# A change to a kernel

A Trainium2 kernel in raw Bass. Each change is traced through the code before it is run; then its result is given, and at the end why.

## The inputs

From the reference program:

~~~python
kernel_name = 'mk_xattn_seq_d1_seqx_r2_71ac46'
~~~

The reference program's inputs, by name, type and shape:

~~~text
x: float32 [16, 1024, 512]
ctx_1024: float32 [16, 64, 512]
mask_BxSxS2_ik1: int32 [16, 1024, 64]
L0_xattn_Wq: float32 [512, 1024]
L0_xattn_bq: float32 [1024]
L0_xattn_Wk: float32 [512, 1024]
L0_xattn_bk: float32 [1024]
L0_xattn_Wv: float32 [512, 1024]
L0_xattn_bv: float32 [1024]
L0_xattn_Wo: float32 [1024, 512]
L0_xattn_bo: float32 [512]
L0_xattn_gamma: float32 [512]
L0_xattn_beta: float32 [512]
~~~

## The kernel

This version passes the check below. Parts that the changes do not touch are left out, as marked.

~~~python
from contextlib import ExitStack
import concourse.bass as bass
from concourse import mybir
F32 = mybir.dt.float32
F16 = mybir.dt.float16
BF16 = mybir.dt.bfloat16
I32 = mybir.dt.int32
ALU = mybir.AluOpType
ACT = mybir.ActivationFunctionType
AX = mybir.AxisListType
P = 128
B, T, D = 16, 1024, 512
H, DK, NK = 16, 64, 64
HD = H * DK
HK = H * NK
DC = D // P
NP = HD // P
GB = 2
NG = B // GB
TT = 512
UB = T // TT
UNITS = GB * UB
NU = B * UB
TB = TT // P
KC = GB * NK
GT = NP * DC // 2
UT = NP * GB
QU = 4
FT = GT + UT
SBANKS, GBANKS, OBANKS, RBANKS = 2, 4, 4, 3
EARLY = NP // 2
W_SCALE, CTX_SCALE, X_SCALE = 64.0, 4.0, 4.0
K_SCALE, G_SCALE = 8.0, 16.0
V_SCALE, U_SCALE, P_SCALE = 32.0, 64.0, 1024.0
MASKED = -1.0e30
TINY, LN_EPS = 1e-15, 1e-5
COPIES = 3
def build(nc, xT, x, ctxT, maskT, wk, wqT, wv, wo, bk, bq, bv, bo, gamma, beta,
          sel_sum_d, sel_bc_d, part_d, out):
    scores_d = nc.dram_tensor("scores", (NU - UB, P, NP * TT), F32, kind="Internal").ap()
    u_d = nc.dram_tensor("u_halves", (B, P, NP * 2 * D), F16, kind="Internal").ap()
    with ExitStack() as ctx:
        def sb(name, shape, dt=F32, scope=ctx):
            return scope.enter_context(nc.sbuf_tensor(name, shape, dt))
        s32 = sb("s32", [P, 2, NP, TT])
        sel_sum, sel_bc = sb("sel_sum", [P, NP // 2, 32]), sb("sel_bc", [P, NP, 2, P], BF16)
        least = sb("least", [P, 1])
        score_max, key_max, neg_max = sb("score_max", [P, 1]), sb("key_max", [P, 1]), sb("neg_max", [P, 1])
        scores_phase(nc, xT, ctxT, maskT, wk, wqT, wv, wo, bk, bq, bv, sel_bc_d, scores_d, u_d,
                     s32, sel_bc, score_max, least)
        output_phase(nc, x, scores_d, u_d, bo, gamma, beta, sel_sum_d, part_d, out,
                     s32, sel_sum, sel_bc, score_max, least, key_max, neg_max)
def split_product(pe, out, lhs, rhs, first, last):
    (lhs_hi, lhs_lo), (rhs_hi, rhs_lo) = lhs, rhs
    pe.matmul(out, lhs_hi, rhs_hi, start=first, stop=False)
    pe.matmul(out, lhs_hi, rhs_lo, start=False, stop=False)
    return pe.matmul(out, lhs_lo, rhs_hi, start=False, stop=last)
def add_product(pe, out, lhs, rhs):
    (lhs_hi, lhs_lo), (rhs_hi, rhs_lo) = lhs, rhs
    pe.matmul(out, lhs_hi, rhs_hi, start=False, stop=False, skip_group_check=True)
    pe.matmul(out, lhs_hi, rhs_lo, start=False, stop=False, skip_group_check=True)
    return pe.matmul(out, lhs_lo, rhs_hi, start=False, stop=False, skip_group_check=True)
def project_heads(pe, banks, w_hi, w_lo, ctx_hi, ctx_lo, ready, pairs=range(NP)):
    for p in pairs:
        o = banks[p // 4][:, (p % 4) * KC:(p % 4 + 1) * KC]
        cols = slice(p * P, (p + 1) * P)
        for c in range(DC):
            mm = split_product(pe, o, (w_hi[:, c, cols], w_lo[:, c, cols]),
                               (ctx_hi[:, c, :], ctx_lo[:, c, :]), c == 0, c == DC - 1)
        if p % 4 == 3:
            mm.then_inc(ready, 1)
def rows_of(h):
    return slice(h * DK, (h + 1) * DK)
def of_head(kv, h, rows):
    return kv[rows_of(rows), :, :, h, :].rearrange("r p b k -> r (p b) k")
def projected(kv32, h):
    return kv32[rows_of(h), :, :].rearrange("r p (b k) -> r (p b) k", b=GB)
def split_heads(dve, kv_lo, kv_hi, kv32, scale, done):
    for h in range(2):
        dve.scalar_tensor_tensor(of_head(kv_lo, h, h), projected(kv32, h), scale, of_head(kv_hi, h, h),
                                 ALU.mult, ALU.subtract).then_inc(done, 1)
def fold_head_outputs(pe, bank, kv_hi, kv_lo, wo2, p, b):
    for k, half in enumerate((kv_hi, kv_lo)):
        for h in range(2):
            mm = pe.matmul(bank[rows_of(h), :], half[:, p, b, h, :], wo2[:, p, h, :],
                           start=(k == 0), stop=(k == 1), skip_group_check=True)
    return mm
def scores_phase(nc, xT, ctxT, maskT, wk, wqT, wv, wo, bk, bq, bv, sel_bc_d, scores_d, u_d,
                 s32, sel_bc, score_max, least):
    with ExitStack() as ctx:
        def sb(name, shape, dt=F32):
            return ctx.enter_context(nc.sbuf_tensor(name, shape, dt))
        def sem(name):
            return ctx.enter_context(nc.semaphore(name))
        def bank(name):
            return ctx.enter_context(nc.psum_tensor(name, [P, 512], F32))
# ... lines 97 to 134 left out
        def chunk(i):
            return weights[i // 4][i % 4]
        def weight_parts(i):
            c, w32_i = i % 4, staging(i)
            if i // 4 in (0, 2):
                hi, lo = (wk_hi, wk_lo) if i < 4 else (wv_hi, wv_lo)
                yield hi[:, c, :], lo[:, c, :], w32_i
            else:
                w2 = wq2 if i < 8 else wo2
                for h in range(2):
                    yield (*(w2[rows_of(rows), 2 * c:2 * c + 2, h, :] for rows in (h, 1 - h)),
                           w32_i[rows_of(h), :].rearrange("r (p d) -> r p d", p=2))
        def staging(i):
            if i < 8:
                return s32[:, i // 4, 2 * (i % 4):2 * (i % 4) + 2, :].rearrange("r p t -> r (p t)")
            return w32[:, i % 2, :]
        def w_loaded(i):
            return (w_in[i], 16) if i < 8 else (staged_in[i % 2], 16 * ((i - 8) // 2 + 1))
        split_behind = [{0: 8, 1: 9, 2: 10, 3: 11, 5: 12, 7: 13}, {1: 14, 3: 15}]
        quad_behind = [{}, {6: 0}, {1: 1, 4: 2, 7: 3}, {}]
        def u_tile(g, q, j):
            return g * FT + GT + QU * q + j, QU * q + j
        def u_half(q, j, half):
            return u_out[:, q % 2, j // 2, j % 2, half, :]
        block = ctx.enter_context(nc.Block())
        @block.sync
        def _(sp):
            def load_weight(i):
                if i >= 10:
                    sp.wait_ge(w_lo_done, i - 1)
                sp.dma_start(staging(i), chunk(i)).then_inc(w_loaded(i)[0], 16)
            def load_sel():
                sp.wait_ge(w_lo_done, 16)
                for i in range(2):
                    sp.dma_start(w32[:, i, :], sel_bc_d[i]).then_inc(w_loaded(16 + i)[0], 16)
            def load_ctx(g):
                sp.dma_start(ctx32[:, :, :], ctxT[:, :, bass.ds(g * KC, KC)].rearrange("c p k -> p c k"))\
                  .then_inc(ctx_in, 16)
            def load_x(n, b, u):
                sp.wait_ge(x_lo_done, n + 1)
                sp.dma_start(x32[:, u % 2, :, :],
                             xT[bass.ds(b, 1), :, :, (u % 2) * TT:(u % 2 + 1) * TT]
                             .rearrange("a c p t -> p (a c) t")).then_inc(x_in[u % 2], 16)
            def load_mask(b):
                sp.wait_ge(mask_ready, b + 1)
                for h in range(2):
                    sp.dma_start(mask32[h * NK:(h + 1) * NK, :],
                                 maskT[bass.ds(b, 1), :, :].rearrange("a k t -> (a k) t")).then_inc(mask_in, 16)
            def store_scores(n, u):
                sp.wait_ge(s_masked, (n + 2) * NP)
                sp.dma_start(scores_d[bass.ds(n, 1), :, :].rearrange("a p n -> p (a n)"),
                             s32[:, u % 2, :, :].rearrange("r p t -> r (p t)")).then_inc(s_stored[u % 2], 16)
            def store_u(g, q):
                for b in range(GB):
                    sp.wait_ge(f_lo_done, g * FT + GT + QU * q + 2 * (b + 1) + GBANKS)
                    sp.dma_start(u_d[bass.ds(g * GB + b, 1), :, 4 * q * D:4 * (q + 1) * D].rearrange("a p n -> p (a n)"),
                                 u_out[:, q % 2, b, :, :, :].rearrange("r p k d -> r (p k d)"))\
                      .then_inc(u_stored[q % 2], 16)
# ... lines 193 to 195 left out
            for half, w in enumerate((bk, bv)):
                sp.dma_start(bkv[:, half, :], w).then_inc(small_in, 16)
            sp.dma_start(bq32[:, :], bq).then_inc(small_in, 16)
            for i in range(8):
# ... lines 200 to 203 left out
            def group(g, first, last):
                if first:
                    load_weight(8)
                    load_weight(9)
                load_mask(g * GB + 1)
                if not last:
                    sp.wait_ge(ctx_lo_done, g + 1)
                    load_ctx(g + 1)
                for u in range(UNITS):
                    if not (last and u >= UNITS - 2):
                        load_x(g * UNITS + u + 2, g * GB + (u + 2) // UB, u)
                    if u == 2 and not last:
                        load_mask(g * GB + 2)
                    for i in {0: range(10, 14), 1: range(14, 16)}.get(u, ()) if first else ():
                        load_weight(i)
                    if first and u == 2:
                        load_sel()
                    if u == 1:
                        store_u(g, 0)
                    if u == 2:
                        store_u(g, 1)
                        store_u(g, 2)
                    if not (last and u >= UNITS - UB):
                        store_scores(g * UNITS + u, u)
                    if u == 2:
                        store_u(g, 3)
# ... lines 230 to 237 left out
        def _(pe):
            pe.sem_inc(s_summed, 2 * NP)
            def project_keys(g):
                pe.wait_ge(ctx_lo_done, g + 1)
                pe.wait_ge(kv32_done, 2 * g * NP)
                project_heads(pe, ps_k, wk_hi, wk_lo, ctx_hi, ctx_lo, kv_summed)
            def project_values(g, first):
                pe.wait_ge(c_ready, g + 1)
                if first:
                    pe.wait_ge(w_lo_done, 12)
                project_heads(pe, ps_k, wv_hi, wv_lo, ctx_hi, ctx_lo, kv_summed)
            def bias(g, pairs):
                for p in pairs:
                    for b in range(GB):
                        o = ps_k[0][:, 2 * (GB * p + b):2 * (GB * p + b) + 2]
                        for k, half in enumerate((kv_hi, kv_lo)):
                            mm = pe.matmul(o, half[:, p, b, :, :].rearrange("r h k -> r (h k)"), bq2[:, p, :],
                                           start=(k == 0), stop=(k == 1))
                if p == NP - 1:
                    mm.then_inc(c_summed, 1)
            def fold_q(g, p):
                if p == 0:
                    pe.wait_ge(kv_hi_done, 8 * g + 4)
                    pe.wait_ge(kv_lo_done, 4 * g + 2)
                for i in (2 * p, 2 * p + 1):
# ... lines 263 to 265 left out
                    for j in range(2):
                        cols = slice((2 * dp + j) * P, (2 * dp + j + 1) * P)
                        for h in range(2):
                            for k, half in enumerate((kv_hi, kv_lo)):
                                mm = pe.matmul(tile[:, j, :, h, :], wq2[:, p, h, cols], half[:, p, :, h, :],
                                               start=(k == 0), stop=(k == 1))
                    mm.then_inc(f_summed, 1)
            def fold_o(g, q, first):
                if q == 0:
                    pe.wait_ge(kv_hi_done, 8 * g + 8)
                    pe.wait_ge(kv_lo_done, 4 * g + 4)
                if first:
                    pe.wait_ge(w_lo_done, 13 + q)
                for j in range(QU):
                    i, f = u_tile(g, q, j)
                    pe.wait_ge(f_lo_done, i + 1)
                    fold_head_outputs(pe, ps_f[f % GBANKS], kv_hi, kv_lo, wo2, 2 * q + j % 2, j // 2)\
                        .then_inc(f_summed, 1)
            def scores(g, u, first):
                n, b = g * UNITS + u, u // UB
                pe.wait_ge(x_lo_done, n + 3)
                for p in range(NP):
                    if u == 0 and p < NP - EARLY:
                        fold_q(g, EARLY + p)
                    if u == 0:
                        pe.wait_ge(f_lo_done, g * FT + 2 * p + 2 + GBANKS)
                    pe.wait_ge(s_out, n * NP + p + 1)
                    for c in range(DC):
                        mm = split_product(pe, ps_s[p % SBANKS][:, :],
                                           (g_hi[:, p, c, b, :], g_lo[:, p, c, b, :]),
                                           (x_hi[:, u % 2, c, :], x_lo[:, u % 2, c, :]), c == 0, c == DC - 1)
                    mm.then_inc(s_summed, 1)
                    if p in quad_behind[u]:
                        fold_o(g, quad_behind[u][p], first)
            def group(g, first, last):
                for p in range(EARLY):
                    fold_q(g, p)
                    bias(g, (2 * p, 2 * p + 1))
                for u in range(UNITS):
                    scores(g, u, first)
                    if u == 0:
                        project_values(g, first)
                    if u == 2 and not last:
                        project_keys(g + 1)
# ... lines 310 to 319 left out
        def _(act):
            act.sem_inc(s_out, SBANKS)
            def split_weight(i):
                act.wait_ge(*w_loaded(i))
                for hi, _, w in weight_parts(i):
                    rounded = act.activation(hi, w, ACT.Copy, scale=W_SCALE)
                rounded.then_inc(w_hi_done, 1)
            def split_ctx(g):
                act.wait_ge(ctx_in, 16 * (g + 1))
                if not (isinstance(g, int) and g == 0):
                    act.wait_ge(kv_summed, 4 * g)
                act.activation(ctx_hi[:, :, :], ctx32[:, :, :], ACT.Copy, scale=CTX_SCALE).then_inc(ctx_hi_done, 1)
            def round_x(g, u):
                act.wait_ge(x_in[u % 2], g * (8 * UNITS) + 16 * (u // 2 + 1))
                act.wait_ge(s_summed, (g * UNITS + u + 1) * NP)
                act.activation(x_hi[:, u % 2, :, :], x32[:, u % 2, :, :], ACT.Copy, scale=X_SCALE)\
                   .then_inc(x_hi_done, 1)
            def kv_out(i, half):
                if not (isinstance(i, int) and i == 0):
                    act.wait_ge(kv_lo_done, 2 * i)
                for p in range(NP):
                    if p % 4 == 0:
                        act.wait_ge(kv_summed, 2 * i + p // 4 + 1)
                    act.activation(kv32[:, p, :], ps_k[p // 4][:, (p % 4) * KC:(p % 4 + 1) * KC], ACT.Identity,
                                   bias=bkv[:, half, p:p + 1], scale=1 / (W_SCALE * CTX_SCALE)).then_inc(kv32_done, 1)
            def round_kv(i, scale, other):
                if not other:
                    act.wait_ge(kv32_done, NP * (i + 1))
                for h in range(2):
                    rows = 1 - h if other else h
                    act.activation(of_head(kv_hi, h, rows), projected(kv32, h), ACT.Copy, scale=scale)\
                       .then_inc(kv_hi_done, 1)
            def round_g(g, p):
                if p == 0:
                    act.wait_ge(s_summed, (g * UNITS + 2) * NP)
                for i in (2 * p, 2 * p + 1):
                    dp = i % 2
                    act.wait_ge(f_summed, g * FT + i + 1)
                    act.activation(g_hi[:, p, 2 * dp:2 * dp + 2, :, :].rearrange("r c b k -> r (c b k)"),
                                   ps_f[i % GBANKS][:, :], ACT.Copy, scale=G_SCALE / (W_SCALE * K_SCALE))\
                       .then_inc(f_hi_done, 1)
            def round_u(g, q, first):
                if not (first and q < 2):
                    act.wait_ge(u_stored[q % 2], 32 * (2 * g + q // 2))
                for j in range(QU):
                    i, f = u_tile(g, q, j)
                    act.wait_ge(f_summed, i + 1)
                    act.activation(u_half(q, j, 0), ps_f[f % GBANKS][:, :], ACT.Copy,
                                   scale=U_SCALE / (W_SCALE * V_SCALE)).then_inc(f_hi_done, 1)
            def copy_sel(i):
                act.wait_ge(*w_loaded(16 + i))
                act.activation(sel_bc[:, 4 * i:4 * i + 4, :, :].rearrange("r p t k -> r (p t k)"),
                               w32[:, i, :], ACT.Copy)
            def scores_out(g, u, first, last):
# ... lines 374 to 384 left out
                for p in range(NP):
# ... lines 386 to 389 left out
                    act.activation(s32[:, u % 2, p, :], ps_s[p % SBANKS][:, :], ACT.Identity, bias=c_bias[:, k:k + 1],
                                   scale=1 / (G_SCALE * X_SCALE)).then_inc(s_out, 1)
                    if u == 1 and p < 2:
                        round_kv(2 * g + 1, V_SCALE, p == 1)
# ... lines 394 to 405 left out
            def group(g, first, last):
                for p in range(EARLY):
                    round_g(g, p)
                for u in range(UNITS):
                    scores_out(g, u, first, last)
# ... lines 411 to 426 left out
        def _(dve):
# ... lines 428 to 436 left out
            def split_weight(i):
                dve.wait_ge(w_hi_done, i + 1)
                for hi, lo, w in weight_parts(i):
                    split = dve.scalar_tensor_tensor(lo, w, W_SCALE, hi, ALU.mult, ALU.subtract)
                split.then_inc(w_lo_done, 1)
            def split_ctx(g):
                dve.wait_ge(ctx_hi_done, g + 1)
                dve.scalar_tensor_tensor(ctx_lo[:, :, :], ctx32[:, :, :], CTX_SCALE, ctx_hi[:, :, :],
                                         ALU.mult, ALU.subtract).then_inc(ctx_lo_done, 1)
            def split_x(g, u):
                dve.wait_ge(x_hi_done, g * UNITS + u + 1)
                dve.scalar_tensor_tensor(x_lo[:, u % 2, :, :], x32[:, u % 2, :, :], X_SCALE, x_hi[:, u % 2, :, :],
                                         ALU.mult, ALU.subtract).then_inc(x_lo_done, 1)
            def split_kv(i, scale):
                dve.wait_ge(kv_hi_done, 4 * i + 2)
                split_heads(dve, kv_lo, kv_hi, kv32, scale, kv_lo_done)
            def split_g(g, p):
                for i in (2 * p, 2 * p + 1):
                    dp = i % 2
                    at = lambda a: a[:, p, 2 * dp:2 * dp + 2, :, :].rearrange("r c b k -> r (c b k)")
                    dve.wait_ge(f_hi_done, g * FT + i + 1)
                    dve.scalar_tensor_tensor(at(g_lo), ps_f[i % GBANKS][:, :], G_SCALE / (W_SCALE * K_SCALE), at(g_hi),
                                             ALU.mult, ALU.subtract).then_inc(f_lo_done, 1)
            def split_u(g, q):
                for j in range(QU):
                    i, f = u_tile(g, q, j)
                    dve.wait_ge(f_hi_done, i + 1)
                    dve.scalar_tensor_tensor(u_half(q, j, 1), ps_f[f % GBANKS][:, :], U_SCALE / (W_SCALE * V_SCALE),
                                             u_half(q, j, 0), ALU.mult, ALU.subtract).then_inc(f_lo_done, 1)
            def bias(g):
                dve.wait_ge(c_summed, g + 1)
                dve.wait_ge(s_out, g * UNITS * NP + SBANKS)
                for h in range(2):
                    c = ps_k[0][rows_of(h), 0:2 * NP * GB].rearrange("r (n h) -> r n h", h=2)[:, :, h]
                    scaled = dve.tensor_scalar(c_bias[rows_of(h), :], c, 1 / (W_SCALE * K_SCALE), None, ALU.mult)
                scaled.then_inc(c_ready, 1)
            def mask(g, j):
                b = g * GB + j
                dve.wait_ge(mask_in, 32 * (b + 1))
                dve.tensor_scalar(mask_add[:, j % GB, :], mask32[:, :], -MASKED, MASKED, ALU.mult, ALU.add)\
                   .then_inc(mask_ready, 1)
                dve.wait_ge(mask_ready, b + 2)
                dve.tensor_reduce(mask_min[:, :], mask_add[:, j % GB, :], axis=AX.X, op=ALU.min).then_inc(least_steps, 1)
                dve.wait_ge(least_steps, 2 * b + 2)
                dve.tensor_tensor(least[:, :], least[:, :], mask_min[:, :], ALU.min).then_inc(least_steps, 1)
            def raise_max(k, p):
                dve.wait_ge(s_masked, k + NP)
                dve.wait_ge(max_steps, k + 2)
                dve.tensor_tensor(score_max[:, :], score_max[:, :], tile_max[:, (p + 1) % 2:(p + 1) % 2 + 1],
                                  ALU.max).then_inc(max_steps, 1)
            def mask_scores(g, u, first, last):
                n, j, t0 = g * UNITS + u, u // UB, (u % UB) * TT
                for p in range(NP):
                    if u == 0 and p < NP - EARLY:
                        split_g(g, EARLY + p)
                    dve.wait_ge(s_out, n * NP + p + 1 + SBANKS)
                    raise_max(n * NP + p, p)
                    dve.tensor_tensor_reduce(s32[:, u % 2, p, :], s32[:, u % 2, p, :], mask_add[:, j, t0:t0 + TT],
# ... lines 495 to 510 left out
            def group(g, first, last):
                for p in range(EARLY):
                    split_g(g, p)
                bias(g)
                for u in range(UNITS):
                    mask_scores(g, u, first, last)
            split_ctx(0)
            dve.wait_ge(bq_done, 2)
            for h in range(2):
                dve.scalar_tensor_tensor(bq2[rows_of(1 - h), :, h], bq32[rows_of(h), :], W_SCALE,
                                         bq2[rows_of(h), :, h], ALU.mult, ALU.subtract).then_inc(bq_done, 1)
            dve.wait_ge(zeroed, 1)
            for i in range(8):
# ... lines 524 to 526 left out
            mask(0, 0)
            group(0, True, False)
            with dve.Fori(1, NG - 1) as g:
                group(g, False, False)
            group(NG - 1, False, True)
            raise_max(NU * NP, NP)
def output_phase(nc, x, scores_d, u_d, bo, gamma, beta, sel_sum_d, part_d, out,
                 s32, sel_sum, sel_bc, score_max, least, key_max, neg_max):
    HT = TT // 2
    with ExitStack() as ctx:
        def sb(name, shape, dt=F32):
            return ctx.enter_context(nc.sbuf_tensor(name, shape, dt))
        def sem(name):
            return ctx.enter_context(nc.semaphore(name))
        def bank(name):
            return ctx.enter_context(nc.psum_tensor(name, [P, 512], F32))
        u2 = sb("u2", [P, 2, NP, 2, D], F16)
        p_hi, p_lo = sb("p_hi", [P, 2, NP, TT], F16), sb("p_lo", [P, 2, NP, TT], F16)
        y32 = sb("y32", [P, UNITS, TB, D])
        gamma_b, beta_b, bo_b = sb("gamma_b", [P, D]), sb("beta_b", [P, D]), sb("bo_b", [P, D])
        part = sb("part", [P, 2])
        den = sb("den", [P, HT])
        r_hi, r_mid, r_all = sb("r_hi", [P, HT], BF16), sb("r_mid", [P, HT], BF16), sb("r_all", [P, 2, HT], BF16)
        stats, mean_var = sb("stats", [P, TB, 6]), sb("mean_var", [P, TB, 2])
        var_eps, rstd, shift = sb("var_eps", [P, TB]), sb("rstd", [P, TB]), sb("shift", [P, TB])
        minus_half, ln_eps = sb("minus_half", [P, 1]), sb("ln_eps", [P, 1])
        ps_sum = bank("ps_sum")
        r32, rest = ps_sum[:, HT:2 * HT], ps_sum[:, 0:HT]
        ps_bc = [bank(f"ps_bc{i}") for i in range(RBANKS)]
        ps_o = [bank(f"ps_o{i}") for i in range(OBANKS)]
        sum_in, affine_in, consts_done = sem("sum_in"), sem("affine_in"), sem("consts_done")
        key_max_done, max_local, max_global, max_done = (sem(n) for n in (
            "key_max_done", "max_local", "max_global", "max_done"))
        s_in = [sem(f"s_in{i}") for i in range(2)]
        u_in = [sem(f"u_in{i}") for i in range(2)]
        x_in = [sem(f"xres_in{i}") for i in range(UNITS)]
        exp_done, e_summed = sem("exp_done"), sem("e_summed")
        den_done, r_done, r_hi_done = sem("den_done"), sem("r_done"), sem("r_hi_done")
        rest_done, r_mid_done, r_all_done = sem("rest_done"), sem("r_mid_done"), sem("r_all_done")
        r_spread, p_scaled = sem("r_spread"), sem("p_scaled")
        p_hi_done, p_lo_done = sem("p_hi_done"), sem("p_lo_done")
        o_written = sem("o_written")
        o_summed, y_added, mean_done = sem("o_summed"), sem("y_added"), sem("mean_done")
        eps_added, rstd_done, shift_done = sem("eps_added"), sem("rstd_done"), sem("shift_done")
        normed, scaled, shifted, bo_filled = sem("normed"), sem("scaled"), sem("shifted"), sem("bo_filled")
        y_stored = [sem(f"y_stored{i}") for i in range(UNITS)]
        spread_at = {(0, 2): 0, (0, 5): 1, (1, 0): 2, (1, 3): 3, (1, 6): 4, (2, 1): 5, (2, 4): 6, (2, 7): 7}
        sums_at = (1, 7)
        def tokens(a, b, u):
            t0 = (u % UB) * TT
            return a[bass.ds(b, 1), t0:t0 + TT, :].rearrange("a (n p) d -> p (a n) d", p=P)
        block = ctx.enter_context(nc.Block())
        @block.sync
        def _(sp):
            def load_scores(n, u):
                sp.wait_ge(p_scaled, (n - 1) * NP)
                sp.dma_start(s32[:, u % 2, :, :].rearrange("r p t -> r (p t)"),
                             scores_d[bass.ds(n - UB, 1), :, :].rearrange("a p n -> p (a n)"))\
                  .then_inc(s_in[u % 2], 16)
            def load_x(g, u):
                s = u % UNITS
                sp.wait_ge(y_stored[s], 16 * g + 16 * (u // UNITS) + 16)
                sp.dma_start(y32[:, s, :, :], tokens(x, g * GB + u // UB, u)).then_inc(x_in[s], 16)
            def load_u(half, place):
                sp.dma_start(u2[:, half, :, :, :].rearrange("r p k d -> r (p k d)"),
                             u_d[bass.ds(place, 1), :, :].rearrange("a p n -> p (a n)")).then_inc(u_in[half], 16)
            def store_y(g, u):
                sp.wait_ge(shifted, (g * UNITS + u + 1) * TB)
                sp.dma_start(tokens(out, g * GB + u // UB, u % UNITS), y32[:, u % UNITS, :, :])\
                  .then_inc(y_stored[u % UNITS], 16)
            for i in range(UNITS):
                sp.sem_inc(y_stored[i], 16)
            sp.dma_start(sel_sum[:, :, :], sel_sum_d).then_inc(sum_in, 16)
            sp.dma_start(part[:, :], part_d).then_inc(sum_in, 16)
            load_u(0, B - 1)
            for to, of in ((gamma_b, gamma), (beta_b, beta), (bo_b, bo)):
                sp.dma_start(to[:, :], of.rearrange("(a d) -> a d", a=1).to_broadcast([P, D])).then_inc(affine_in, 16)
            load_x(0, 0)
            load_x(0, 1)
            def group(g, first, last):
                for u in range(UNITS):
                    if not (last and u >= UNITS - 2):
                        load_scores(g * UNITS + u + 2, u)
                        load_x(g, u + 2)
                    if u % UB == 0 and not (last and u == UB):
                        if not (first and u == 0):
                            sp.wait_ge(o_summed, (g * UNITS + u) * TB + 2 * TB)
                        load_u(1 - u // UB, g * GB + u // UB)
                    if not (first and u == 0):
                        store_y(g, u - 1)
            group(0, True, False)
            with sp.Fori(1, NG - 1) as g:
                group(g, False, False)
            group(NG - 1, False, True)
            for t in range(TB):
                sp.wait_ge(shifted, NU * TB - TB + t + 1)
                sp.dma_start(tokens(out, B - 1, UNITS - 1)[:, t, :], y32[:, UNITS - 1, t, :])\
                  .then_inc(y_stored[UNITS - 1], 16)
            for i in range(UNITS - 1):
                sp.wait_ge(y_stored[i], 16 + 16 * NG)
            sp.wait_ge(y_stored[UNITS - 1], 16 + 16 * (NG - 1 + TB))
        @block.tensor
        def _(pe):
            pe.sem_inc(o_summed, 2 * TB)
            def sums(n, s):
                if not (isinstance(n, int) and n == 0):
                    pe.wait_ge(r_all_done, n)
                for i in range(4):
                    if i % 2 == 0:
                        pe.wait_ge(exp_done, 2 * n + i // 2 + 1)
                    for q in range(4):
                        th, p = q // 2, 4 * (q % 2) + i
                        mm = pe.matmul(ps_sum[32 * q:32 * q + 32, 0:HT], sel_sum[:, i, :],
                                       s32[:, s, p, th * HT:(th + 1) * HT],
                                       start=(i == 0), stop=(i == 3), skip_group_check=True)
                mm.then_inc(e_summed, 1)
            def spread(n, s, p):
                if p == 0:
                    pe.wait_ge(r_all_done, n + 1)
                pe.wait_ge(p_lo_done, n * NP + (p + 1 if p >= RBANKS else (2, 3, 1)[p]))
                for th in range(2):
                    mm = pe.matmul(ps_bc[p % RBANKS][:, th * HT:(th + 1) * HT], sel_bc[:, p, th, :], r_all[:, s, :],
                                   start=True, stop=True)
                mm.then_inc(r_spread, 1)
            def unit(g, u, last):
                n, s, b = g * UNITS + u, u % 2, u // UB
                more, more2 = not (last and u == UNITS - 1), not (last and u >= UNITS - 2)
                if u % UB == 0:
                    pe.wait_ge(u_in[b], 16 * g + 16)
                for t in range(TB):
                    pe.wait_ge(bo_filled, n * TB + t + 1)
                    for p in range(NP):
                        if more and (t, p) in spread_at:
                            spread(n + 1, 1 - s, spread_at[t, p])
                        if more2 and (t, p) == sums_at:
                            sums(n + 2, s)
                        if t == 0:
                            pe.wait_ge(p_lo_done, n * NP + p + 1 + RBANKS)
                        cols = slice(t * P, (t + 1) * P)
                        mm = add_product(pe, ps_o[t % OBANKS][:, :], (p_hi[:, s, p, cols], p_lo[:, s, p, cols]),
                                         (u2[:, b, p, 0, :], u2[:, b, p, 1, :]))
                    mm.then_inc(o_summed, 1)
            def group(g, last):
                for u in range(UNITS):
                    unit(g, u, last)
            for o in ps_o:
                mm = pe.matmul(o[:, :], sel_bc[:, 0, 0, :], sel_bc[:, 0:2, :, :].rearrange("r p t k -> r (p t k)"),
                               start=True, stop=True)
            mm.then_inc(o_written, 1)
            pe.wait_ge(sum_in, 32)
            sums(0, 0)
            for p in range(NP):
                spread(0, 0, p)
            sums(1, 1)
            with pe.Fori(0, NG - 1) as g:
                group(g, False)
            group(NG - 1, True)
        @block.scalar
        def _(act):
            def exps(n, u, half):
                if not isinstance(n, int) or n >= UB:
                    act.wait_ge(s_in[u % 2], 8 * n - 8 * (u % 2))
                e = s32[:, u % 2, :, :].rearrange("r (a b) t -> r a b t", a=2)[:, :, 2 * half:2 * half + 2, :]
                act.activation(e, e, ACT.Exp, bias=neg_max[:, 0:1]).then_inc(exp_done, 1)
            def r_first(n):
                act.wait_ge(r_done, n + 1)
                act.activation(r_hi[:, :], r32, ACT.Copy).then_inc(r_hi_done, 1)
            def r_second(n):
                act.wait_ge(rest_done, n + 1)
                act.activation(r_mid[:, :], rest, ACT.Copy).then_inc(r_mid_done, 1)
            def round_p(n, s, p):
                if p == 0:
                    act.wait_ge(o_summed, TB * n + TB)
                act.wait_ge(p_scaled, n * NP + p + 1)
                act.activation(p_hi[:, s, p, :], ps_bc[p % RBANKS][:, :], ACT.Copy).then_inc(p_hi_done, 1)
            def fill(n, t):
                act.wait_ge(y_added, n * TB + t + 1)
                act.activation(ps_o[t % OBANKS][:, :], bo_b[:, :], ACT.Copy, scale=P_SCALE * U_SCALE).then_inc(bo_filled, 1)
            def norm(g, u, t):
                act.wait_ge(shift_done, (g * UNITS + u) * TB + t + 1)
                y = y32[:, u, t, :]
                act.activation(y, y, ACT.Identity, bias=shift[:, t:t + 1], scale=rstd[:, t:t + 1]).then_inc(normed, 1)
            def group(g, last):
                for u in range(UNITS):
                    n, s = g * UNITS + u, (u + 1) % 2
                    more, more2 = not (last and u == UNITS - 1), not (last and u >= UNITS - 2)
                    halves = lambda *ps: [round_p(n + 1, s, p) for p in ps] if more else None
                    halves(0, 1)
                    if more2:
                        exps(n + 2, u, 0)
                    halves(2)
                    if more2:
                        exps(n + 2, u, 1)
                    halves(3)
                    if more:
                        fill(n + 1, 0)
                    norm(g, u, 0)
                    halves(4, 5)
                    if more2:
                        r_first(n + 2)
                    if more:
                        fill(n + 1, 1)
                    norm(g, u, 1)
                    halves(6)
                    if more2:
                        r_second(n + 2)
                    halves(7)
                    if more:
                        fill(n + 1, 2)
                    norm(g, u, 2)
                    if more:
                        fill(n + 1, 3)
                    norm(g, u, 3)
            act.wait_ge(max_done, 1)
            exps(0, 0, 0)
            exps(0, 0, 1)
            exps(1, 1, 0)
            exps(1, 1, 1)
            r_first(0)
            r_second(0)
            act.wait_ge(affine_in, 48)
            act.wait_ge(o_written, 1)
            for p in range(NP):
                round_p(0, 0, p)
                if p % 2 == 1:
                    fill(0, p // 2)
            r_first(1)
            r_second(1)
            with act.Fori(0, NG - 1) as g:
                group(g, False)
            group(NG - 1, True)
        @block.vector
        def _(dve):
            dve.sem_inc(p_lo_done, RBANKS)
            dve.sem_inc(y_added, OBANKS)
            def invert(n):
                dve.wait_ge(e_summed, n + 1)
                dve.tensor_scalar(den[:, :], ps_sum[:, 0:HT], TINY, None, ALU.add).then_inc(den_done, 1)
                dve.wait_ge(den_done, n + 1)
                dve.reciprocal(r32, den[:, :]).then_inc(r_done, 1)
            def second_part(n):
                dve.wait_ge(r_hi_done, n + 1)
                dve.scalar_tensor_tensor(rest, r_hi[:, :], part[:, 0:1], r32, ALU.mult, ALU.add)\
                   .then_inc(rest_done, 1)
            def third_part(n, s):
                dve.wait_ge(r_mid_done, n + 1)
                if not (isinstance(n, int) and n < 2):
                    dve.wait_ge(r_spread, (n - 1) * NP)
                dve.scalar_tensor_tensor(r_all[:, s, :], r_mid[:, :], part[:, 1:2], rest, ALU.mult, ALU.add)\
                   .then_inc(r_all_done, 1)
            def scale_p(n, s, p):
                dve.wait_ge(r_spread, n * NP + p + 1)
                spread = ps_bc[p % RBANKS][:, :]
                dve.tensor_tensor(spread, s32[:, s, p, :], spread, ALU.mult).then_inc(p_scaled, 1)
            def split_p(n, s, p):
                dve.wait_ge(p_hi_done, n * NP + p + 1)
                dve.tensor_tensor(p_lo[:, s, p, :], ps_bc[p % RBANKS][:, :], p_hi[:, s, p, :], ALU.subtract)\
                   .then_inc(p_lo_done, 1)
            def residual(g, u, t):
                n = g * UNITS + u
                k = n * TB + t
                if t == 0:
                    dve.wait_ge(x_in[u], 16 * g + 16)
                dve.wait_ge(o_summed, k + 1 + 2 * TB)
                y = y32[:, u, t, :]
                dve.scalar_tensor_tensor(y, ps_o[t % OBANKS][:, :], 1 / (P_SCALE * U_SCALE), y, ALU.mult, ALU.add)\
                   .then_inc(y_added, 1)
                dve.wait_ge(y_added, k + 1 + OBANKS)
                dve.bn_stats(stats[:, t, :], y)
                dve.drain()
                dve.bn_aggr(mean_var[:, t, :], stats[:, t, :]).then_inc(mean_done, 1)
            def shift_of(g, u, t):
                k = (g * UNITS + u) * TB + t + 1
                dve.wait_ge(rstd_done, k)
                dve.tensor_scalar(shift[:, t:t + 1], mean_var[:, t, 0:1], rstd[:, t:t + 1], -1.0, ALU.mult, ALU.mult)\
                   .then_inc(shift_done, 1)
            def group(g, last):
                for u in range(UNITS):
                    n, s = g * UNITS + u + 1, (u + 1) % 2
                    more, more2 = not (last and u == UNITS - 1), not (last and u >= UNITS - 2)
                    scale = lambda p: scale_p(n, s, p) if more else None
                    split = lambda p: split_p(n, s, p) if more else None
                    scale(0)
                    scale(1)
                    split(0)
                    scale(2)
                    split(1)
                    residual(g, u, 0)
                    scale(3)
                    split(2)
                    shift_of(g, u, 0)
                    scale(4)
                    split(3)
                    if more2:
                        invert(n + 1)
                    residual(g, u, 1)
                    scale(5)
                    split(4)
                    shift_of(g, u, 1)
                    scale(6)
                    split(5)
                    if more2:
                        second_part(n + 1)
                    scale(7)
                    split(6)
                    residual(g, u, 2)
                    if more2:
                        third_part(n + 1, 1 - s)
                    split(7)
                    shift_of(g, u, 2)
                    residual(g, u, 3)
                    shift_of(g, u, 3)
            dve.tensor_scalar(key_max[:, :], least[:, :], -1.0, MASKED, ALU.mult, ALU.add).then_inc(key_max_done, 1)
            dve.wait_ge(key_max_done, 1)
            dve.tensor_tensor(score_max[:, :], score_max[:, :], key_max[:, :], ALU.max).then_inc(max_local, 1)
            dve.wait_ge(max_global, 1)
            dve.tensor_scalar(neg_max[:, :], key_max[:, :], -1.0, None, ALU.mult).then_inc(max_done, 1)
            dve.wait_ge(sum_in, 32)
            invert(0)
            second_part(0)
            third_part(0, 0)
            for p in range(NP):
                scale_p(0, 0, p)
                if p > 0:
                    split_p(0, 0, p - 1)
            split_p(0, 0, NP - 1)
            invert(1)
            second_part(1)
            third_part(1, 1)
            with dve.Fori(0, NG - 1) as g:
                group(g, False)
            group(NG - 1, True)
        @block.gpsimd
        def _(pool):
            pool.wait_ge(max_local, 1)
            pool.partition_all_reduce(key_max[:, :], score_max[:, :], P, bass.bass_isa.ReduceOp.max)\
                .then_inc(max_global, 1)
            pool.memset(minus_half[:, :], -0.5).then_inc(consts_done, 1)
            pool.memset(ln_eps[:, :], LN_EPS).then_inc(consts_done, 1)
            pool.wait_ge(consts_done, 2)
            pool.wait_ge(affine_in, 48)
            def inv_std(g, u, t):
                k = (g * UNITS + u) * TB + t + 1
                pool.wait_ge(mean_done, k)
                pool.tensor_tensor(var_eps[:, t:t + 1], mean_var[:, t, 1:2], ln_eps[:, :], ALU.add)\
                    .then_inc(eps_added, 1)
                pool.wait_ge(eps_added, k)
                pool.tensor_tensor(rstd[:, t:t + 1], var_eps[:, t:t + 1], minus_half[:, :], ALU.pow)\
                    .then_inc(rstd_done, 1)
            def affine(g, u, t):
                k = (g * UNITS + u) * TB + t + 1
                y = y32[:, u, t, :]
                pool.wait_ge(normed, k)
                pool.tensor_tensor(y, y, gamma_b[:, :], ALU.mult).then_inc(scaled, 1)
                pool.wait_ge(scaled, k)
                pool.tensor_tensor(y, y, beta_b[:, :], ALU.add).then_inc(shifted, 1)
            def group(g):
                for u in range(UNITS):
                    for t in range(TB):
                        inv_std(g, u, t)
                        affine(g, u, t)
            with pool.Fori(0, NG) as g:
                group(g)
def kernel(**inputs):
# ... lines 891 to 894 left out
    def columns(v):
        return v.reshape(-1, P).T
    sel_sum = np.zeros((P, NP // 2, 32), np.float32)
    sel_bc = np.zeros((P, NP, 2, P), np.float32)
# ... lines 899 to 925 left out
    for name, v in arrays.items():
        arrays[name] = v = np.ascontiguousarray(v)
        aps[name] = nc.dram_tensor(name + "_in", v.shape, mybir.dt.from_np(v.dtype), kind="ExternalInput").ap()
    out = nc.dram_tensor("out", (B, T, D), F32, kind="ExternalOutput").ap()
# ... lines 930 to 934 left out
~~~

## The check

Each version is built for the chip and then run in the instruction-level simulator with its race detector on. The run must end, and the outputs must be finite and agree with the reference within bounds. A version can fail by a data race, a semaphore race, a deadlock, NaN or inf, wrong values, a read of memory that it has not written, or a refusal by the build. The simulator fills memory that was never written with NaN and refuses most reads of bytes that still belong to an earlier tile.

## Change 1, to the kernel above

~~~diff
--- before.py
+++ after.py
@@ -27,7 +27,7 @@
 UT = NP * GB
 QU = 4
 FT = GT + UT
-SBANKS, GBANKS, OBANKS, RBANKS = 2, 4, 4, 3
+SBANKS, GBANKS, OBANKS, RBANKS = 2, 4, 3, 4
 EARLY = NP // 2
 W_SCALE, CTX_SCALE, X_SCALE = 64.0, 4.0, 4.0
 K_SCALE, G_SCALE = 8.0, 16.0
@@ -570,8 +570,14 @@
         eps_added, rstd_done, shift_done = sem("eps_added"), sem("rstd_done"), sem("shift_done")
         normed, scaled, shifted, bo_filled = sem("normed"), sem("scaled"), sem("shifted"), sem("bo_filled")
         y_stored = [sem(f"y_stored{i}") for i in range(UNITS)]
-        spread_at = {(0, 2): 0, (0, 5): 1, (1, 0): 2, (1, 3): 3, (1, 6): 4, (2, 1): 5, (2, 4): 6, (2, 7): 7}
-        sums_at = (1, 7)
+        spread_at = {(0, 2): 0, (2, 0): 1}
+        sums_at = (1, 5)
+        order = (0, 4, 1, 5, 2, 6, 3, 7)
+        def o_bank(u, t):
+            k = u * TB + t
+            return ps_o[1 if k == UNITS * TB - 1 else k % OBANKS]
+        def o_since(u, t):
+            return {0: 4, 1: 2, 2: 4, UNITS * TB - 1: 2}.get((u * TB + t) % (UNITS * TB), OBANKS)
         def tokens(a, b, u):
             t0 = (u % UB) * TT
             return a[bass.ds(b, 1), t0:t0 + TT, :].rearrange("a (n p) d -> p (a n) d", p=P)
@@ -640,14 +646,17 @@
                                        s32[:, s, p, th * HT:(th + 1) * HT],
                                        start=(i == 0), stop=(i == 3), skip_group_check=True)
                 mm.then_inc(e_summed, 1)
-            def spread(n, s, p):
-                if p == 0:
+            def spread(n, s, half):
+                if half == 0:
                     pe.wait_ge(r_all_done, n + 1)
-                pe.wait_ge(p_lo_done, n * NP + (p + 1 if p >= RBANKS else (2, 3, 1)[p]))
-                for th in range(2):
-                    mm = pe.matmul(ps_bc[p % RBANKS][:, th * HT:(th + 1) * HT], sel_bc[:, p, th, :], r_all[:, s, :],
-                                   start=True, stop=True)
-                mm.then_inc(r_spread, 1)
+                pe.wait_ge(p_lo_done, n * NP + half * RBANKS + RBANKS)
+                for j in range(RBANKS):
+                    p = order[half * RBANKS + j]
+                    for th in range(2):
+                        q = 2 * th + p // 4
+                        mm = pe.matmul(ps_bc[j][:, th * HT:(th + 1) * HT], sel_bc[32 * q:32 * q + 32, p, th, :],
+                                       r_all[32 * q:32 * q + 32, s, :], start=True, stop=True, skip_group_check=True)
+                mm.then_inc(r_spread, RBANKS)
             def unit(g, u, last):
                 n, s, b = g * UNITS + u, u % 2, u // UB
                 more, more2 = not (last and u == UNITS - 1), not (last and u >= UNITS - 2)
@@ -655,15 +664,15 @@
                     pe.wait_ge(u_in[b], 16 * g + 16)
                 for t in range(TB):
                     pe.wait_ge(bo_filled, n * TB + t + 1)
-                    for p in range(NP):
-                        if more and (t, p) in spread_at:
-                            spread(n + 1, 1 - s, spread_at[t, p])
-                        if more2 and (t, p) == sums_at:
+                    for i, p in enumerate(order):
+                        if more2 and (t, i) == sums_at:
                             sums(n + 2, s)
+                        if more and (t, i) in spread_at:
+                            spread(n + 1, 1 - s, spread_at[t, i])
                         if t == 0:
-                            pe.wait_ge(p_lo_done, n * NP + p + 1 + RBANKS)
+                            pe.wait_ge(p_lo_done, n * NP + i + 1 + RBANKS)
                         cols = slice(t * P, (t + 1) * P)
-                        mm = add_product(pe, ps_o[t % OBANKS][:, :], (p_hi[:, s, p, cols], p_lo[:, s, p, cols]),
+                        mm = add_product(pe, o_bank(u, t)[:, :], (p_hi[:, s, p, cols], p_lo[:, s, p, cols]),
                                          (u2[:, b, p, 0, :], u2[:, b, p, 1, :]))
                     mm.then_inc(o_summed, 1)
             def group(g, last):
@@ -675,8 +684,8 @@
             mm.then_inc(o_written, 1)
             pe.wait_ge(sum_in, 32)
             sums(0, 0)
-            for p in range(NP):
-                spread(0, 0, p)
+            for half in range(2):
+                spread(0, 0, half)
             sums(1, 1)
             with pe.Fori(0, NG - 1) as g:
                 group(g, False)
@@ -694,14 +703,14 @@
             def r_second(n):
                 act.wait_ge(rest_done, n + 1)
                 act.activation(r_mid[:, :], rest, ACT.Copy).then_inc(r_mid_done, 1)
-            def round_p(n, s, p):
-                if p == 0:
+            def round_p(n, s, i):
+                if i == 0:
                     act.wait_ge(o_summed, TB * n + TB)
-                act.wait_ge(p_scaled, n * NP + p + 1)
-                act.activation(p_hi[:, s, p, :], ps_bc[p % RBANKS][:, :], ACT.Copy).then_inc(p_hi_done, 1)
-            def fill(n, t):
-                act.wait_ge(y_added, n * TB + t + 1)
-                act.activation(ps_o[t % OBANKS][:, :], bo_b[:, :], ACT.Copy, scale=P_SCALE * U_SCALE).then_inc(bo_filled, 1)
+                act.wait_ge(p_scaled, n * NP + i + 1)
+                act.activation(p_hi[:, s, order[i], :], ps_bc[i % RBANKS][:, :], ACT.Copy).then_inc(p_hi_done, 1)
+            def fill(n, u, t):
+                act.wait_ge(y_added, n * TB + t + 1 + TB - o_since(u % UNITS, t))
+                act.activation(o_bank(u % UNITS, t)[:, :], bo_b[:, :], ACT.Copy, scale=P_SCALE * U_SCALE).then_inc(bo_filled, 1)
             def norm(g, u, t):
                 act.wait_ge(shift_done, (g * UNITS + u) * TB + t + 1)
                 y = y32[:, u, t, :]
@@ -719,23 +728,23 @@
                         exps(n + 2, u, 1)
                     halves(3)
                     if more:
-                        fill(n + 1, 0)
+                        fill(n + 1, u + 1, 0)
                     norm(g, u, 0)
                     halves(4, 5)
                     if more2:
                         r_first(n + 2)
                     if more:
-                        fill(n + 1, 1)
+                        fill(n + 1, u + 1, 1)
                     norm(g, u, 1)
                     halves(6)
                     if more2:
                         r_second(n + 2)
                     halves(7)
                     if more:
-                        fill(n + 1, 2)
+                        fill(n + 1, u + 1, 2)
                     norm(g, u, 2)
                     if more:
-                        fill(n + 1, 3)
+                        fill(n + 1, u + 1, 3)
                     norm(g, u, 3)
             act.wait_ge(max_done, 1)
             exps(0, 0, 0)
@@ -749,7 +758,7 @@
             for p in range(NP):
                 round_p(0, 0, p)
                 if p % 2 == 1:
-                    fill(0, p // 2)
+                    fill(0, 0, p // 2)
             r_first(1)
             r_second(1)
             with act.Fori(0, NG - 1) as g:
@@ -758,7 +767,7 @@
         @block.vector
         def _(dve):
             dve.sem_inc(p_lo_done, RBANKS)
-            dve.sem_inc(y_added, OBANKS)
+            dve.sem_inc(y_added, TB)
             def invert(n):
                 dve.wait_ge(e_summed, n + 1)
                 dve.tensor_scalar(den[:, :], ps_sum[:, 0:HT], TINY, None, ALU.add).then_inc(den_done, 1)
@@ -774,13 +783,14 @@
                     dve.wait_ge(r_spread, (n - 1) * NP)
                 dve.scalar_tensor_tensor(r_all[:, s, :], r_mid[:, :], part[:, 1:2], rest, ALU.mult, ALU.add)\
                    .then_inc(r_all_done, 1)
-            def scale_p(n, s, p):
-                dve.wait_ge(r_spread, n * NP + p + 1)
-                spread = ps_bc[p % RBANKS][:, :]
-                dve.tensor_tensor(spread, s32[:, s, p, :], spread, ALU.mult).then_inc(p_scaled, 1)
-            def split_p(n, s, p):
-                dve.wait_ge(p_hi_done, n * NP + p + 1)
-                dve.tensor_tensor(p_lo[:, s, p, :], ps_bc[p % RBANKS][:, :], p_hi[:, s, p, :], ALU.subtract)\
+            def scale_p(n, s, i):
+                dve.wait_ge(r_spread, n * NP + i + 1)
+                spread = ps_bc[i % RBANKS][:, :]
+                dve.tensor_tensor(spread, s32[:, s, order[i], :], spread, ALU.mult).then_inc(p_scaled, 1)
+            def split_p(n, s, i):
+                dve.wait_ge(p_hi_done, n * NP + i + 1)
+                p = order[i]
+                dve.tensor_tensor(p_lo[:, s, p, :], ps_bc[i % RBANKS][:, :], p_hi[:, s, p, :], ALU.subtract)\
                    .then_inc(p_lo_done, 1)
             def residual(g, u, t):
                 n = g * UNITS + u
@@ -789,9 +799,9 @@
                     dve.wait_ge(x_in[u], 16 * g + 16)
                 dve.wait_ge(o_summed, k + 1 + 2 * TB)
                 y = y32[:, u, t, :]
-                dve.scalar_tensor_tensor(y, ps_o[t % OBANKS][:, :], 1 / (P_SCALE * U_SCALE), y, ALU.mult, ALU.add)\
+                dve.scalar_tensor_tensor(y, o_bank(u, t)[:, :], 1 / (P_SCALE * U_SCALE), y, ALU.mult, ALU.add)\
                    .then_inc(y_added, 1)
-                dve.wait_ge(y_added, k + 1 + OBANKS)
+                dve.wait_ge(y_added, k + 1 + TB)
                 dve.bn_stats(stats[:, t, :], y)
                 dve.drain()
                 dve.bn_aggr(mean_var[:, t, :], stats[:, t, :]).then_inc(mean_done, 1)
@@ -811,28 +821,28 @@
                     split(0)
                     scale(2)
                     split(1)
-                    residual(g, u, 0)
                     scale(3)
                     split(2)
+                    residual(g, u, 0)
+                    split(3)
                     shift_of(g, u, 0)
-                    scale(4)
-                    split(3)
                     if more2:
                         invert(n + 1)
+                    scale(4)
+                    scale(5)
                     residual(g, u, 1)
-                    scale(5)
                     split(4)
-                    shift_of(g, u, 1)
+                    if more2:
+                        second_part(n + 1)
                     scale(6)
                     split(5)
-                    if more2:
-                        second_part(n + 1)
                     scale(7)
                     split(6)
-                    residual(g, u, 2)
+                    shift_of(g, u, 1)
                     if more2:
                         third_part(n + 1, 1 - s)
                     split(7)
+                    residual(g, u, 2)
                     shift_of(g, u, 2)
                     residual(g, u, 3)
                     shift_of(g, u, 3)
~~~

### Trace

1. The hunks in order.
 - Constants: `OBANKS` 4→3, `RBANKS` 3→4. These size `ps_o` and `ps_bc`, and also some semaphore seeds.
 - `spread_at`, `sums_at`, `order`, `o_bank`, `o_since`: new schedule tables and a bank map.
 - `spread`: works by halves, on 32-row slices of `sel_bc` and `r_all`, with banks `ps_bc[j]`, and increments `r_spread` by 4.
 - `unit`: head pairs follow `order`; output bank is `o_bank(u, t)`; `p_lo_done` waits follow position i.
 - PE prologue: two half spreads.
 - `round_p`, `fill`: position indexing; `fill` waits on `y_added` with a distance.
 - ACT group and prologue: `fill` takes u.
 - DVE: `y_added` seed becomes `TB`; `scale_p` and `split_p` use `order[i]`; `residual` uses `o_bank` and `TB`; the DVE group is reordered.

2. PSUM space. `ps_sum` is 1 bank, `ps_bc` is 4, `ps_o` is 3, which makes 8 banks of 2 KiB. The Trainium skill's PSUM page gives 8 banks per partition, so they fit.

3. Is the bank map consistent with `o_since`? For k = 0..15 the banks are 0,1,2,0,1,2,0,1,2,0,1,2,0,1,2, and then 1 for k=15.
 - k=0 of the next group reuses bank 0, last used at k=12: distance 4, table 4.
 - k=1 reuses bank 1, last used at k=15: distance 2, table 2.
 - k=2 reuses bank 2, last used at k=14: distance 4, table 4.
 - k=15 reuses bank 1 from k=13: distance 2, table 2.
 - All others have distance 3, the default `OBANKS`.
 The distances are right.

4. Does the `fill` wait match them? `y_added` is seeded with 4 and gains 1 per residual, so after residual K it is K+5. The fill of tile k waits for k+1+4-since, which is exactly residual k-since done. First trips:
 - `fill(0, 0, 0)`: 1+4-4 = 1, met by the seed.
 - `fill(0, 0, 1)`: 2+4-2 = 4, met by the seed.
 - `fill(0, 0, 2)`: 3+4-4 = 3, met by the seed.
 - `fill(0, 0, 3)`: 4+4-3 = 5, not met by the seed.
 The last one needs `residual(0, 0, 0)`, which is reasonable for memory because tile 3 reuses bank 0 of tile 0.

5. Can that residual run before ACT gets past `fill(0, 0, 3)`? The ACT prologue has `for p in range(NP): round_p(0, 0, p)` and `if p % 2 == 1: fill(0, 0, p // 2)`, so at p=7 it issues `fill(0, 0, 3)`. Only afterwards come `r_first(1)`, `r_second(1)` and the group loop. ACT, by the Trainium skill's PSUM page, is a strict FIFO queue, so nothing behind the wait overtakes it.

 On DVE, the prologue after `split_p(0, 0, NP - 1)` is `invert(1)`, then `second_part(1)`, then `third_part(1, 1)`, and only then the group loop containing `residual(g, u, 0)`. `second_part(1)` has `dve.wait_ge(r_hi_done, n + 1)`, that is 2. `r_hi_done` is incremented only in `r_first`: once by `r_first(0)`, and the second time by `r_first(1)`, which stands behind `fill(0, 0, 3)` on ACT.

 The cycle is: ACT at `y_added >= 5` needs residual 0 on DVE; DVE at `r_hi_done >= 2` needs `r_first(1)` on ACT.

6. Is there another source of either increment? `y_added` is raised by `dve.sem_inc(y_added, TB)`, which is 4, and by `residual` alone. `r_hi_done` is raised by `r_first` alone. Before the change the wait was n·TB+t+1 = 4 against a seed of `OBANKS` = 4, so the prologue filled all four tiles without a residual. With three banks that is no longer so. Even if `r_first(1)` had run, the DVE group reaches `residual(g, u, 0)` only after `split(0)`, `split(1)` and `split(2)` of unit 1. These need `p_hi_done` 9 to 11 from `round_p(1, …)` in the ACT group, also behind the fill. The cycle is closed on every schedule.

7. Does everything before that point progress, so that the hang is reached?
 - `spread(0, 0, 0)` waits `p_lo_done >= 4`, the seed.
 - Its last matmul sets `r_spread` to 4, so `scale_p` 0..3 run; `round_p` and `split_p` 0..3 follow.
 - `spread(0, 0, 1)` waits 8, met after four splits.
 - `scale_p(0, 0, 4)` needs `r_spread` 5. DVE has by then issued splits 0..2 only, because the prologue runs `scale_p(p)` before `split_p(p-1)`. At p=4 it calls `scale_p(0, 0, 4)` first, which needs the second spread, which needs `p_lo_done` 8, that is `split_p(0, 0, 3)`, queued after it on DVE.

 So DVE already stops here: an earlier cycle, PE at `p_lo_done >= 8` with value 7 and DVE at `r_spread >= 5` with value 4. The DVE prologue loop is untouched by the diff, while the group was rearranged to place `split(3)` before `scale(4)`. ACT would stop after `round_p(0, 0, 3)` at `p_scaled >= 5`. This one comes ahead of step 5.

8. The remaining places.
 - In `spread`, th=0 and th=1 of one head pair write the same bank `ps_bc[j]` from row tiles q and q+2. The Trainium skill's PSUM page says different row tiles may not access one bank at the same time. Whether the simulator flags two matmuls of one queue is not shown.
 - The row slices match what `sums` writes: q = 2·th + p//4, with p = 4·(q%2)+i.
 - The two `start=True` matmuls overwrite disjoint columns and nothing accumulates there.
 - `r_spread` by 4 on the last matmul is consistent with `n * NP + i + 1`, since matmuls complete in order.

9. Weighing. The row-tile bank sharing is a possible conflict on the chip and uncertain under this check. The cycle of step 7 is certain: it uses only counts on printed lines and is met in the output phase's prologue. The cycle of step 5 would follow were it absent. The forecast is that the output phase stops with PE, DVE and ACT waiting on one another.

Verdict before the run: it deadlocks (chance of passing: 3 in 100).

### Result

The version failed with a data race.

~~~text
PsumBankConflict: PSUM bank conflict (core 0): PE WRITE(ps_bc0) and the earlier PE WRITE(ps_bc0) both use PSUM bank 1, partitions 0-31, and nothing orders them: the earlier instruction is PE instruction #6420 and engine PE is only synchronized with PE instructions through #6419. PSUM collision: two Tensor Engine matmuls from different row tiles (stationary operands at SBUF partitions 0 and 64, tiling mode 32x128) write the same PSUM bank quadrant (partitions 0-127 and 0-127) without ordering. The PE array runs different row tiles of one tiling mode concurrently; on trn2 this is NRT error 1004 (PSUM_COLLISION) at 4 or more fp32 columns per matmul and silently wrong sums at 1-2 columns.
Prior Instruction I-5288 :  PE Matmult wait:S[p_lo_done]>=4 out=[dt.float32@ps_bc0_set:[[512, 128], [1, 256]]] in=[dt.bfloat16@r_all_set:[[512, 32], [1, 256]], dt.bfloat16@sel_bc_set:[[2048, 32], [1, 128]]] start_tensor_calc=True stop_tensor_calc=True tile_size=(32, 128) tile_position=(0, 0) 
Current Instruction I-5289 :  PE Matmult out=[dt.float32@ps_bc0_set+256:[[512, 128], [1, 256]]] in=[dt.bfloat16@r_all_set+32768:[[512, 32], [1, 256]], dt.bfloat16@sel_bc_set+131200:[[2048, 32], [1, 128]]] start_tensor_calc=True stop_tensor_calc=True tile_size=(32, 128) tile_position=(64, 0) 
~~~

## Trying a fix

Step 8 found it: I-5288 and I-5289 are `th` 0 and 1 of pair 0 in `ps_bc0`, row tiles 0 and 64. They need a completion wait between them. The patch also mends the stops of steps 5 and 7 and their likes in the ACT group.

~~~diff
--- before.py
+++ after.py
@@ -564,5 +564,5 @@
         den_done, r_done, r_hi_done = sem("den_done"), sem("r_done"), sem("r_hi_done")
         rest_done, r_mid_done, r_all_done = sem("rest_done"), sem("r_mid_done"), sem("r_all_done")
-        r_spread, p_scaled = sem("r_spread"), sem("p_scaled")
+        r_spread, p_scaled, th_spread = sem("r_spread"), sem("p_scaled"), sem("th_spread")
         p_hi_done, p_lo_done = sem("p_hi_done"), sem("p_lo_done")
         o_written = sem("o_written")
@@ -651,7 +651,10 @@
                     pe.wait_ge(r_all_done, n + 1)
                 pe.wait_ge(p_lo_done, n * NP + half * RBANKS + RBANKS)
-                for j in range(RBANKS):
-                    p = order[half * RBANKS + j]
-                    for th in range(2):
+                for th in range(2):
+                    if th == 1:
+                        mm.then_inc(th_spread, 1)
+                        pe.wait_ge(th_spread, 2 * n + half + 1)
+                    for j in range(RBANKS):
+                        p = order[half * RBANKS + j]
                         q = 2 * th + p // 4
                         mm = pe.matmul(ps_bc[j][:, th * HT:(th + 1) * HT], sel_bc[32 * q:32 * q + 32, p, th, :],
@@ -728,6 +731,5 @@
                         exps(n + 2, u, 1)
                     halves(3)
-                    if more:
-                        fill(n + 1, u + 1, 0)
+                    fill(n, u, 3)
                     norm(g, u, 0)
                     halves(4, 5)
@@ -735,15 +737,15 @@
                         r_first(n + 2)
                     if more:
-                        fill(n + 1, u + 1, 1)
+                        fill(n + 1, u + 1, 0)
+                    halves(6)
                     norm(g, u, 1)
-                    halves(6)
                     if more2:
                         r_second(n + 2)
                     halves(7)
                     if more:
-                        fill(n + 1, u + 1, 2)
+                        fill(n + 1, u + 1, 1)
                     norm(g, u, 2)
                     if more:
-                        fill(n + 1, u + 1, 3)
+                        fill(n + 1, u + 1, 2)
                     norm(g, u, 3)
             act.wait_ge(max_done, 1)
@@ -758,5 +760,5 @@
             for p in range(NP):
                 round_p(0, 0, p)
-                if p % 2 == 1:
+                if p % 2 == 1 and p < NP - 1:
                     fill(0, 0, p // 2)
             r_first(1)
@@ -856,9 +858,9 @@
             second_part(0)
             third_part(0, 0)
-            for p in range(NP):
-                scale_p(0, 0, p)
-                if p > 0:
-                    split_p(0, 0, p - 1)
-            split_p(0, 0, NP - 1)
+            for half in range(2):
+                for j in range(RBANKS):
+                    scale_p(0, 0, half * RBANKS + j)
+                for j in range(RBANKS):
+                    split_p(0, 0, half * RBANKS + j)
             invert(1)
             second_part(1)
~~~

Waiting on `th_spread` orders all four first writes before the second writes. Splits 0 to 3 now precede `scale_p(0, 0, 4)`. Tile 3 is filled in its own unit, after `residual(g, u, 0)` or, at `u` = 3, `residual(g, u, 1)` can run; fills 1 and 2 follow `halves(7)`, and `norm(g, u, 1)` follows `halves(6)`. Fill order and counts stay. The main risk is a further ordering fault; passing is likely. Chance of passing: 80 in 100.

The patched version passed the check.

The run confirms that the patched version meets every check in the simulator, though it was not run on a chip. The patch cures the fault. Its other hunks were not tested alone. It gives up overlap between the `th` passes: each pass uses only two row tiles, 0 and 32 or 64 and 96. Taking `th` as `j // 2` first and its opposite second would use four, each in its own bank.

## Why change 1 failed

The rule is in the Trainium skill's PSUM page: different row tiles may not write one bank at once, and disjoint columns do not help. The old `spread` used full `sel_bc[:, p, th, :]` and `r_all[:, s, :]`, all 128 rows, so there was only one row tile.

A chip would be harmed: that page measured error 1004 at 4 or more fp32 columns, and these write 256.

The trace in hindsight. Step 8 found the pair but left it with "Whether the simulator flags two matmuls of one queue is not shown", and step 9 ranked it "uncertain under this check". The check names data races, and the page names this kind of pair as a collision; neither exempts one queue. Order in time was not compared either: the conflict is the second matmul of `spread(0, 0, 0)`, before PE reaches `p_lo_done >= 8`.

The cycles themselves hold by count, but were not run. Step 7: the seed 4 plus three splits gives 7, while `scale_p(0, 0, 4)` precedes `split_p(0, 0, 3)`. Step 7's second bullet lets `split_p` 0..3 follow, which its last bullet rightly cuts to 0..2. The patched version issues all four splits of a half before the next half's scales, so it lacks that cycle. Step 5: `fill(0, 0, 3)` needs `y_added` 5 against a seed of 4, ahead of `r_first(1)`. The patched version skips it in the ACT prologue through `p < NP - 1`, and issues it in the ACT group as `fill(n, u, 3)`.

The trace did not follow the ACT group, where three more cycles stood by count. At `u` = 0, `fill(n + 1, u + 1, 1)` waits for `residual(g, u, 2)`, which DVE issues after `split(7)`, while `halves(7)` stood behind that fill. `norm(g, u, 1)` waits for `shift_of(g, u, 1)`, which follows `split(6)`, while `halves(6)` stood behind that `norm`. At `u` = 0, `fill(n + 1, u + 1, 3)` waits for `residual(g, u + 1, 0)`, which DVE issues after `split(2)` of its next unit, while the `halves` of ACT's next unit stood behind that fill. The patched version moves all three.

To carry over. When a matmul is cut to 32-row slices of its operands, list the row tile and the PSUM bank of each neighbouring matmul: two row tiles of one tiling mode in one bank and quadrant need a completion wait or an explicit drain between them, whatever columns they write. Rank two faults by which one the program reaches first.
